# A change to a kernel

A Trainium2 kernel in raw Bass. Each change is traced through the code before it is run; then its result is given, and at the end why.

## The inputs

From the reference program:

~~~python
kernel_name = 'mk_decoder_preln_d1_seqx_r4_0d55a5'
~~~

The reference program's inputs, by name, type and shape:

~~~text
x: float32 [4, 1024, 256]
ctx_1024: float32 [4, 64, 256]
L0_attn_log_A: float32 [256, 64]
L0_attn_B_param: float32 [256, 64]
L0_attn_C_param: float32 [256, 64]
L0_attn_D_param: float32 [256]
L0_attn_log_dt: float32 [256]
L0_attn_ln_gamma: float32 [256]
L0_attn_ln_beta: float32 [256]
L0_attn_W_out: float32 [256, 256]
L0_attn_b_out: float32 [256]
L0_xattn_W_out: float32 [256, 256]
L0_xattn_b_out: float32 [256]
L0_ffn_w1_w: float32 [1024, 256]
L0_ffn_w1_s: float32 [1024]
L0_ffn_w2_w: float32 [1024, 256]
L0_ffn_w2_s: float32 [1024]
L0_ffn_h1_w: float32 [1024, 1024]
L0_ffn_h1_s: float32 [1024]
L0_ffn_h2_w: float32 [1024, 1024]
L0_ffn_h2_s: float32 [1024]
L0_ffn_w3_w: float32 [256, 1024]
L0_ffn_w3_s: float32 [256]
~~~

## The kernel

This version passes the check below. Parts that the changes do not touch are left out, as marked.

~~~python
import numpy as np
import concourse.bass as bass
from concourse import mybir
from contextlib import ExitStack
F32 = mybir.dt.float32
F32R = mybir.dt.float32r
I32 = mybir.dt.int32
ACT = mybir.ActivationFunctionType
ALU = mybir.AluOpType
AX = mybir.AxisListType
P = 128
BATCH, T, DM = 4, 1024, 256
# ... lines 13 to 15 left out
BC = BATCH * CH
TOK = BATCH * T
TILES = TOK // P
KEYS, HEADS, HD = 64, 16, 16
HID = 1024
BLK = 512
NBLK = TOK // BLK
TPB = BLK // P
EPS = 1e-5
DH = DM // P
HC = HID // P
# ... lines 27 to 29 left out
def mixer_program(nc, ctx, a, t):
    def sb(name, shape, dt=F32):
        return ctx.enter_context(nc.sbuf_tensor(name, shape, dt))
    def sem(name):
        return ctx.enter_context(nc.semaphore(name))
    V = sb("V", [P, DM, BC])
    Vf = V[:, :, :].rearrange("p d c -> p (d c)")
    V4 = V[:, :, :].rearrange("p d (b c) -> p d b c", b=BATCH)
    xres = sb("xres", [P, TILES, DM])
# ... lines 39 to 65 left out
    TG = [ring[:, 1024 * k:1024 * (k + 1)] for k in range(2)]
    EE = [ring[:, 1024 * (2 + k):1024 * (3 + k)] for k in range(2)]
    yT = [ring[:, 1024 * k:1024 * (k + 1)] for k in range(2)]
    zb = [ring[:, 1024 * (2 + k):1024 * (3 + k)] for k in range(2)]
    pair = t["pair"]
    coefT = pair[3][:, 0:512]
    alT = pair[3][:, 0:DM]
    wT = pair[3][:, 512:512 + DM]
    hps = [pair[1][:, 512 * k:512 * (k + 1)] for k in range(2)]
    yps = [pair[2][:, 512 * k:512 * (k + 1)] for k in range(2)]
    kps = [pair[3][:, 512 * k:512 * (k + 1)] for k in range(2)]
# ... lines 77 to 82 stand in the diff
    kr_st = [sem(f"kr_st{k}") for k in range(4)]
    kr_pad = sem("kr_pad")
    nm_rdy, stat, aggr, var_rdy, powd, z_rdy, z_g, zt_free = (sem(n) for n in ("nm_rdy", "stat", "aggr", "var_rdy", "powd", "z_rdy", "z_g", "zt_free"))
    w_in = [sem("w_in0"), sem("w_in1")]
    w_t, w_ev = sem("w_t"), sem("w_ev")
    A_in, T_in = [sem("A_in0"), sem("A_in1")], [sem("T_in0"), sem("T_in1")]
    t_mask, e_rdy, g_cp, h_ps, h_scan, dec_rdy = (sem(n) for n in ("t_mask", "e_rdy", "g_cp", "h_ps", "h_scan", "dec_rdy"))
# ... lines 90 to 95 stand in the diff
    awv = a["aW"].rearrange("(c p) k -> p c k", p=P)
    xv = a["x"].rearrange("b t d -> (b t) d").rearrange("(k j p) d -> k p j d", j=4, p=P)
    x1v = x1d.rearrange("(k j p) d -> k p j d", j=4, p=P)
    NW = 3 + HC
    EARLY = 5
    def tg_load(e, g, p):
        e.dma_start(TG[p][0:L, :], bass.AP(t["kr_h"], g * (GRP * L), [[1, L], [1, GRP * L]])).then_inc(T_in[p], 16)
    def al_load(e, g, p):
        e.dma_start(EE[p][0:L, :], bass.AP(t["alS_h"], g * (GRP * N), [[0, L], [1, GRP * N]])).then_inc(A_in[p], 16)
    block = ctx.enter_context(nc.Block())
    @block.sync
    def _(e):
        for v, dst in ((a["logA"], natA), (a["Bp"], natB), (a["Cp"], natC)):
            e.dma_start(dst, v.rearrange("(h p) n -> p h n", p=P)).then_inc(coef_in, 16)
        for h in range(DH):
            e.dma_start(dtc[:, h:h + 1], a["log_dt"][h * P:(h + 1) * P].rearrange("(p o) -> p o", o=1)).then_inc(coef_in, 16)
        for u in range(2):
# ... lines 113 to 118 stand in the diff
        for v, dst in ((a["gamma"], gam), (a["beta"], bet), (a["ab"], bo)):
            e.dma_start(dst[:, :], v.partition_broadcast(P)).then_inc(bc_in, 16)
        e.wait_ge(w_t, 1)
        e.dma_start(stage[:, 0, 0:512].rearrange("p (c k) -> p c k", c=2), awv).then_inc(w_in[0], 16)
        for v in range(2):
            e.wait_ge(w_t, v + 2)
            e.dma_start(stage[:, (1 + v) % 2, :], h1v[v]).then_inc(w_in[(1 + v) % 2], 16)
        for v, c0, n in ((a["s1"], 0, HC), (a["s2"], HC, HC), (a["hs1"], 2 * HC, HC), (a["hs2"], 3 * HC, HC), (a["s3"], 4 * HC, DH)):
            for c in range(n):
                e.dma_start(t["scl"][:, c0 + c:c0 + c + 1], v[c * P:(c + 1) * P].rearrange("(p o) -> p o", o=1)).then_inc(scl_in, 16)
        with e.Fori(0, HC // 2 - 1) as k:
# ... lines 130 to 135 stand in the diff
        e.wait_ge(kr_pad, 16)
        for g in range(2):
            al_load(e, g, g)
            tg_load(e, g, g)
        with e.Fori(1, NGRP // 2) as it:
            for p in range(2):
                e.wait_ge(h_ps, 4 * it + (2 * p - 2))
                al_load(e, 2 * it + p, p)
                e.wait_ge(y_ps, 4 * it + (2 * p - 2))
                tg_load(e, 2 * it + p, p)
        with e.Fori(0, NBLK // 2) as it:
            for p in range(2):
# ... lines 148 to 155 stand in the diff
        e.memset(ident[:, :], 0.0).then_inc(const, 1)
        e.memset(rev[:, :], 0.0).then_inc(const, 1)
        e.memset(ones[:, :], 1.0).then_inc(const, 1)
        e.memset(mhalf[:, :], -0.5).then_inc(const, 1)
        e.iota(esc[:, :], [[0, 1]], base=-L, channel_multiplier=1, allow_small_or_imprecise_dtypes=True).then_inc(const, 1)
        e.wait_ge(const, 5)
        e.affine_select(out=ident[:, :], in_=ident[:, :], compare_op=ALU.not_equal, fill=1.0, base=0,
                        pattern=[[-1, P]], channel_multiplier=1).then_inc(const, 1)
        for h in range(2):
            blk = rev[64 * h:64 * h + 64, 64 * h:64 * h + 64]
            e.wait_ge(const, 6 + h)
# ... lines 167 to 188 left out
        def mask(g, p, turn):
            e.wait_ge(T_in[p], 16 * turn)
            e.sem_inc(step_g, 1)
# ... lines 192 to 204 left out
    def _(e):
# ... lines 206 to 209 left out
        e.activation(a64[:, :], alT[0:N, :], ACT.Exp, scale=-float(L)).then_inc(pk_done, 1)
        for k in range(6):
            e.activation(pk[N:P, k, :], alT[N:P, :], ACT.Exp, scale=-float(2 ** k)).then_inc(pk_done, 1)
        def w_evac(u, dst, src):
            e.wait_ge(w_t, u + 1)
            e.activation(dst, src, ACT.Copy).then_inc(w_ev, 1)
        for u in range(2):
            w_evac(u, t["w1T"][:, :, 512 * u:512 * u + 512].rearrange("p k (c o) -> p c k o", c=4),
                   wps[u][:, :].rearrange("p (c k o) -> p c k o", c=4, k=DH))
        w_evac(2, woT[:, :, :].rearrange("p k (c o) -> p c k o", c=2), wps[0][:, 0:512].rearrange("p (c k o) -> p c k o", c=2, k=DH))
        def h1_evac(v, q):
# ... lines 221 to 226 stand in the diff
        for u in range(8):
            e.wait_ge(k_ps, u + 1)
            if u >= 4:
                e.wait_ge(kr_st[u % 4], 16)
            e.activation(ksb[:, u % 4, :], kps[u % 2], ACT.Copy).then_inc(k_ev, 1)
            if u >= 1:
                row_store(u - 1)
        row_store(7)
        def norm_apply(g):
            e.wait_ge(nm_rdy, g + 1)
            for j in range(4):
                tile = 4 * g + j
                e.wait_ge(zt_free, tile + 1)
                e.activation(zt[:, j, :].unsqueeze(1), xres[:, bass.ds(tile, 1), :], ACT.Identity,
# ... lines 241 to 252 left out
        def entries(g, p):
            e.activation(TG[p][N:P, :], Vf[N:P, bass.ds(g * (GRP * L), GRP * L)], ACT.Copy).then_inc(g_cp, 1)
        def turns(it, half, last):
            for q in range(4):
                o = 4 * it + q
                e.wait_ge(y_ps, o + 1)
                e.activation(Vf[64 * half:64 * half + 64, bass.ds(o * 512 - half * (P * BC), 512)], yps[q % 2][0:L, :], ACT.Copy).then_inc(y_out, 1)
# ... lines 260 to 274 left out
        with e.Fori(0, NBLK // 2) as it:
            for p in range(2):
                e.wait_ge(y_t, 2 * it + (p + 1))
                e.activation(yT[p].rearrange("p (h c t) -> p c h t", h=DH, c=8),
                             pair[p][:, :].rearrange("p (c h t) -> p c h t", c=8, h=DH), ACT.Copy).then_inc(y_tev, 1)
                for j in range(4):
                    tile = 8 * it + (4 * p + j)
                    if j == 0:
                        e.wait_ge(x1_rdy, 2 * it + p)
                    e.activation(zb[p][:, j * DM:(j + 1) * DM].unsqueeze(1), xres[:, bass.ds(tile, 1), :], ACT.Identity,
                                 bias=ng[:, 0, bass.ds(tile, 1)], scale=rs[:, 0, bass.ds(tile, 1)]).then_inc(zb_rdy, 1)
    @block.vector
    def _(e):
# ... lines 288 to 305 left out
        def stats(g, q):
            e.wait_ge(aggr, 4 * g)
            for j in range(4):
                e.bn_stats(st[:, j, :], xres[:, bass.ds(4 * g + j, 1), :].rearrange("p a d -> p (a d)")).then_inc(stat, 1)
            e.wait_ge(stat, 4 * g + 4)
            e.sem_inc(step_v, 1)
# ... lines 312 to 338 left out
        e.memset(zt[:, 0, 0:1], 0.0).then_inc(zt_free, 4)
        e.wait_ge(bc_in, 48)
        e.wait_ge(zt_free, 4)
        stats(1, 1)
        shifts(0, 0)
        with e.Fori(0, TILES // 8 - 1) as k:
            for q in range(2):
                stats(2 * k + (q + 2), q)
                shifts(2 * k + (q + 1), 1 - q)
                to_chunks(2 * k + q)
# ... lines 349 to 354 stand in the diff
        to_chunks(7)
        e.wait_ge(zt_free, TILES + 4)
        for k in range(2):
            e.memset(dec[0:N, k, :].rearrange("p (b c) -> p b c", c=CH)[:, :, 0], 0.0).then_inc(dec0, 1)
        e.wait_ge(dec0, 2)
        e.memset(dec[N:P, 0, 0:1], 0.0).then_inc(x1_rdy, 1)
        with e.Fori(0, DM // OCT // 4) as it:
            for q in range(4):
                o = 4 * it + q
                dv = dec[0:N, q % 2, :].rearrange("p (d b c) -> p d b c", d=OCT, b=BATCH)[:, :, :, 1:CH]
                e.wait_ge(h_scan, o + 1)
                e.tensor_copy(dv, a64[:, bass.ds(OCT * 4 * it + OCT * q, OCT)].unsqueeze(2).unsqueeze(3).to_broadcast([N, OCT, BATCH, CH - 1])).then_inc(dec_rdy, 1)
# ... lines 367 to 372 left out
        with e.Fori(0, NBLK // 2) as it:
            for p in range(2):
# ... lines 375 to 378 left out
                v = xres[:, bass.ds(8 * it + 4 * p, 4), :].rearrange("p j d -> p (j d)")
                e.tensor_tensor(v, v, zb[p], ALU.add).then_inc(x1_rdy, 1)
    @block.tensor
    def _(e):
        e.wait_ge(const, 8)
        e.wait_ge(coef, 9)
        for h in range(DH):
            e.transpose(alT[:, h * P:(h + 1) * P], al2[:, h, :, :].rearrange("p u n -> p (u n)"), ident[:, :])
        for h in range(DH):
            ins = e.transpose(wT[:, h * P:(h + 1) * P], w2d[:, h, :, :].rearrange("p u n -> p (u n)"), ident[:, :])
        ins.then_inc(coef_t, 1)
        def w_transposes(u, ps, srcs):
            for n, src in enumerate(srcs):
                ins = e.transpose(ps[:, n * P:(n + 1) * P], src, ident[:, :])
            ins.then_inc(w_t, 1)
        for u in range(EARLY):
            e.wait_ge(w_in[u % 2], 16 * (u // 2 + 1))
# ... lines 396 to 401 stand in the diff
            if u >= 2:
                e.wait_ge(k_ev, u - 1)
            for q in range(4):
                c = u * 32 + q * 8
                ins = e.matmul(kps[u % 2][32 * q:32 * q + 32, :], ones[N:P, 0:32], Vf[N:P, c * L:(c + 8) * L], start=True, stop=True)
            ins.then_inc(k_ps, 1)
        with e.Fori(0, HC // 2 - 1) as k:
            for q in range(2):
                e.wait_ge(w_in[1 - q], 16 * k + 16 * (3 + q))
                e.wait_ge(w_ev, 2 * k + (q + 4))
# ... lines 412 to 414 left out
        def states(o8, q, first_wait):
            e.wait_ge(*first_wait)
            for c in range(OCT):
                rhs = V4[:, bass.ds(o8 + c, 1), :, 0:CH - 1].rearrange("p a b c -> p (a b) c")
                out = hps[q % 2][0:N, c * BC:(c + 1) * BC].rearrange("p (b c) -> p b c", b=BATCH)[:, :, 1:CH]
# ... lines 420 to 422 left out
        def outputs(o8, q):
            e.sem_inc(step_t, 1)
# ... lines 425 to 429 left out
        def turn(it, last):
            for q in range(4):
# ... lines 432 to 439 left out
                if not (isinstance(it, int) and 4 * it + q < 2):
# ... lines 441 to 454 left out
        def project(i):
# ... lines 456 to 458 left out
            for j in range(TPB):
                for h in range(DH):
                    ins = e.matmul(pair[2 + i % 2][:, j * DM:(j + 1) * DM], yT[i % 2][:, h * BLK + j * P:h * BLK + (j + 1) * P],
                                   woT[:, h, :], start=(h == 0), stop=(h == DH - 1))
            ins.then_inc(pr_ps, 1)
        e.wait_ge(w_ev, NW)
# ... lines 465 to 467 left out
            if i + 1 < NBLK:
                y_transposes(i + 1)
            project(i)
def attention_ffn_program(nc, ctx, a, t):
    def sb(name, shape, dt=F32):
        return ctx.enter_context(nc.sbuf_tensor(name, shape, dt))
    def sem(name):
        return ctx.enter_context(nc.semaphore(name))
    h1 = [sb("h1hi", [P, HC, BLK], F32R), sb("h1lo", [P, HC, BLK], F32R)]
    h2 = [sb("h2hi", [P, HC, BLK], F32R), sb("h2lo", [P, HC, BLK], F32R)]
# ... lines 478 to 492 stand in the diff
    xbo = sb("xbo", [P, DM])
    hmask = sb("hmask", [P, 8])
    st = sb("st2", [P, TPB, 6])
    mv = sb("mv2", [P, TPB, 2])
    lnv = sb("lnv", [P, 3, TPB])
    ve, rs, mh = lnv[:, 0, :], lnv[:, 1, :], lnv[:, 2, :]
    red = sb("red", [P, 3, 2, 8])
    bits = sb("bits", [P, P], I32)
    most = sb("most", [P, 1], I32)
    warm = sb("warm", [P, 2])
# ... lines 503 to 523 stand in the diff
    NW = 5 + HC
    UNITS_AT = [4, 6, 8, 10, 13]
    raw_wide = [a[n].rearrange("(i p) k -> i p k", p=P) for n in ("h1", "h2")]
    raw_narrow = [a["w1"].rearrange("(i p) k -> i p k", p=P), a["w2"].rearrange("(i p) k -> i p k", p=P),
                  a["w3"].rearrange("(i r) (q k) -> i (r q) k", i=NBLK, q=4)]
    sg_flat = sg[:, :, :].rearrange("p a t -> p (a t)")
    CHECK = [10, 11, 12]
    TURN = [2, 5, 8, 11]
    SCORES_AT = [1, 3, 6]
    VALUES_AT = [6, 12]
# ... lines 534 to 545 stand in the diff
            elif u < NW - 1:
                e.dma_start(dst, h2v[u - 4]).then_inc(w_in[u % 2], 16)
# ... lines 548 to 557 stand in the diff
                e.dma_start(vblk[KEYS * d:KEYS * (d + 1), :], a["ctx"][bass.ds(seq, 1)].rearrange("a s d -> (a s) d")).then_inc(S["v_in"], 16)
        def x2_store(j):
            e.wait_ge(S["x2_rdy"], j + 1)
            e.dma_start(blk_rows(x2d, j), x1t[:, :].rearrange("p (j d) -> p j d", j=TPB)).then_inc(S["x2_st"], 16)
        def res_load(i):
            e.wait_ge(S["x2_st"], 16 * i + 16)
            e.wait_ge(S["out_st"], 16 * i)
            e.dma_start(xr[:, :].rearrange("p (j d) -> p j d", j=TPB), blk_rows(x2d, i)).then_inc(S["xr_in"], 16)
        def raw_loads(i):
            for k, src in enumerate(raw_wide):
                e.wait_ge(*((S["v_rdy"], 8 * i + 8) if k == 0 else (S["checked"], 12 * i + 5)))
                e.dma_start(sg_flat, src[bass.ds(i, 1)].rearrange("a p k -> (a p) k")).then_inc(S["raw_in"], 16)
            e.wait_ge(S["checked"], 12 * i + 9)
            for k, src in enumerate(raw_narrow):
                e.dma_start(sg_flat[:, k * DM:(k + 1) * DM], src[bass.ds(i, 1)].rearrange("a p k -> (a p) k")).then_inc(S["raw_in"], 16)
        def out_store(i):
            e.wait_ge(S["fin"], i + 1)
# ... lines 575 to 581 stand in the diff
        with e.Fori(0, NBLK - 2) as i:
            res_load(i)
            raw_loads(i)
            x2_store(i + 1)
            attn_loads(i + 2)
            out_store(i)
        res_load(NBLK - 2)
        raw_loads(NBLK - 2)
        x2_store(NBLK - 1)
        out_store(NBLK - 2)
        res_load(NBLK - 1)
# ... lines 593 to 600 left out
    def _(e):
        e.memset(hmask[:, :], 1.0).then_inc(S["mk"], 1)
        e.memset(mh, -0.5).then_inc(S["mk"], 1)
        e.wait_ge(S["mk"], 2)
        e.affine_select(out=hmask[:, :], in_=hmask[:, :], compare_op=ALU.is_ge, fill=0.0, base=0, pattern=[[-HD, 8]], channel_multiplier=1).then_inc(S["mk"], 1)
        e.wait_ge(S["mk"], 3)
        e.affine_select(out=hmask[:, :], in_=hmask[:, :], compare_op=ALU.is_ge, fill=0.0, base=HD - 1, pattern=[[HD, 8]], channel_multiplier=-1).then_inc(S["mk"], 1)
        e.wait_ge(S["mk"], 4)
# ... lines 609 to 611 left out
        def out_bias(j):
            e.wait_ge(S["nat_rdy"], 8 * j + 4)
            for m in range(TPB):
                v = x1t[:, m * DM:(m + 1) * DM]
                e.tensor_tensor(v, v, xbo[:, :], ALU.add).then_inc(S["x1b"], 1)
        def keys(j):
            e.wait_ge(S["sc_ps"], 4 * j)
            for h in range(DH):
                src = keysT[:, bass.ds(j % NBLK // (T // BLK) * (DH * KEYS) + h * KEYS, KEYS)].unsqueeze(1).to_broadcast([P, 8, KEYS])
                e.tensor_tensor(kblk[:, h * BLK:(h + 1) * BLK].rearrange("p (g k) -> p g k", g=8), src,
                                hmask[:, :].unsqueeze(2).to_broadcast([P, 8, KEYS]), ALU.mult).then_inc(S["k_rdy"], 1)
        def values_clear(j):
            e.wait_ge(S["v_in"], 32 * j + 32)
            for d in range(2):
                e.wait_ge(S["v_rdy2"], 2 * j + d)
                e.sem_inc(S["step_g2"], 1)
                heads = vblk[KEYS * d:KEYS * (d + 1), :].rearrange("p (r g d) -> p r g d", g=2, d=HD)
                e.memset(heads[:, :, 1 - d, :], 0.0).then_inc(S["v_rdy2"], 1)
            e.wait_ge(S["v_rdy2"], 2 * j + 2)
        def body(i, attn):
            if attn:
                rstd(2 * i + 2)
            for m in range(HC - 2):
                e.wait_ge(S["hi"], 24 * i + (m + 1))
                e.tensor_tensor(h1[1][:, m, :], vb[:, m % 2, :], h1[0][:, m, :], ALU.subtract).then_inc(S["lo"], 1)
            if attn:
                values_clear(i + 1)
# ... lines 639 to 645 stand in the diff
        e.wait_ge(S["xbo_in"], 16)
        out_bias(0)
        keys(1)
        rstd(1)
        with e.Fori(0, NBLK - 1) as i:
            body(i, True)
        body(NBLK - 1, False)
    @block.scalar
    def _(e):
        def w_evac(u, dst, src):
            e.wait_ge(S["pw_t"], u + 1)
            e.activation(dst, src, ACT.Copy).then_inc(S["pw_ev"], 1)
        def unit_evac(u):
# ... lines 659 to 661 left out
            elif u < NW - 1:
                dst = w3T[:, :, P * (u - 2):P * (u - 1)] if u < 4 else h2T[:, :, P * (u - 4):P * (u - 3)]
                w_evac(u, dst, src.rearrange("p (k o) -> p k o", k=HC))
# ... lines 665 to 669 left out
        def q_evac(j):
            e.wait_ge(S["nat_t"], 2 * j + 1)
            e.activation(qa[:, :, :].rearrange("p a t -> p (a t)"), pair[3][:, :], ACT.Copy).then_inc(S["t_ev"], 1)
# ... lines 673 to 676 left out
        def turn_evac(j, u):
# ... lines 678 to 681 left out
            e.activation(pT[:, :, first:first + 2 * P].rearrange("p r (b t) -> p b r t", b=2),
                         pair[3][:, :].rearrange("p (b r t) -> p b r t", b=2, r=4), ACT.Copy).then_inc(S["t_ev"], 1)
        def av_evac(j, h):
            e.wait_ge(S["av"], 2 * j + (h + 1))
            e.activation(qa[:, h, :], t_ps[h], ACT.Copy).then_inc(S["t_ev"], 1)
        def z_evac(j):
            e.wait_ge(S["nat_t"], 2 * j + 2)
            e.activation(zT[0][:, :], pair[3][:, :], ACT.Copy).then_inc(S["z_hi"], 1)
        def gated(i, attn):
            for m in range(HC + 1):
                if attn and m == 5:
                    q_evac(i + 1)
                if m < HC:
                    e.wait_ge(S["mm"], 26 * i + (m + 1))
                    e.wait_ge(S["v_rdy"], 8 * i + max(m - 1, 0))
                    e.activation(sg[:, m % 2, :], pair[m % 2][:, 0:512], ACT.Silu, scale=sc1[:, m:m + 1]).then_inc(S["sg_rdy"], 1)
                if m > 0:
                    e.wait_ge(S["v_rdy"], 8 * i + m)
                    e.activation(h1[0][:, m - 1, :], vb[:, (m - 1) % 2, :], ACT.Copy).then_inc(S["hi"], 1)
        def hidden(i, s):
            dst = h2 if s < HC else h1
# ... lines 703 to 706 left out
            e.activation(vb[:, s % 2, :], h_ps[s % 4], ACT.Gelu, scale=sc)
            e.activation(dst[0][:, m, :], h_ps[s % 4], ACT.Gelu, scale=sc).then_inc(S["hi"], 1)
        def out_evac(i, m):
            e.wait_ge(S["mm"], 26 * i + (25 + m))
            e.wait_ge(S["checked"], 12 * i + 13)
            e.activation(sg[:, m, :], h_ps[m], ACT.Copy, scale=sc3[:, m:m + 1]).then_inc(S["o_ev"], 1)
        def body(i, attn):
# ... lines 714 to 720 left out
            for s in range(2 * HC):
                hidden(i, s)
                if attn and s in TURN:
                    u = TURN.index(s)
                    turn_evac(j, u)
                    if u < 3:
                        exp(j, u + 1, turns + (2 * u + 3))
                        table(ACT.Gelu, turns + (2 * u + 4))
                if attn and s in VALUES_AT:
                    av_evac(j, VALUES_AT.index(s))
            out_evac(i, 0)
# ... lines 732 to 739 stand in the diff
        e.wait_ge(S["vb0"], 1)
        for u in range(4):
            unit_evac(UNITS_AT[u])
            exp(0, u, u)
            for w in range(UNITS_AT[u] + 1, UNITS_AT[u + 1]):
                unit_evac(w)
            turn_evac(0, u)
            if u % 2 == 1:
                av_evac(0, u // 2)
        z_evac(0)
        with e.Fori(0, NBLK - 1) as i:
# ... lines 751 to 753 left out
    def _(e):
        e.memset(bits[:, :], 0).then_inc(S["checked"], 1)
        e.memset(warm[:, :], 0.0).then_inc(S["vb0"], 1)
        def stats(n):
            for m in range(TPB):
                e.bn_stats(st[:, m, :], x1t[:, m * DM:(m + 1) * DM]).then_inc(S["stat2"], 1)
            e.wait_ge(S["stat2"], 4 * n + 4)
            e.wait_ge(S["nat_rdy"], 4 * n)
            e.sem_inc(S["step_v2"], 1)
            for m in range(TPB):
# ... lines 764 to 766 left out
        def normed(n):
            e.wait_ge(S["rstd"], n + 1)
            e.wait_ge(S["nat_t"], n)
            for m in range(TPB):
                e.tensor_scalar(nat[:, m, :], x1t[:, m * DM:(m + 1) * DM], mv[:, m, 0:1], rs[:, m:m + 1], ALU.subtract, ALU.mult).then_inc(S["nat_rdy"], 1)
# ... lines 772 to 775 left out
        def spread(k):
            return red[:, k, :, :].unsqueeze(3).to_broadcast([P, 2, 8, KEYS])
# ... lines 778 to 792 left out
        def residual(j):
            e.wait_ge(S["wo_ps"], j + 1)
            e.wait_ge(S["x1b"], 4 * j + 4)
            e.tensor_tensor(x1t[:, :], pair[3][:, :], x1t[:, :], ALU.add).then_inc(S["x2_rdy"], 1)
# ... lines 797 to 800 left out
        def low(i, n, dst):
            e.wait_ge(S["hi"], 24 * i + (n + 1))
            e.tensor_tensor(dst[1][:, n % HC, :], vb[:, n % 2, :], dst[0][:, n % HC, :], ALU.subtract).then_inc(S["lo"], 1)
        def checked(i, k):
            e.wait_ge(S["raw_in"], 80 * i + (16, 32, 80)[k])
            raw = sg_flat.bitcast(I32)
            folds = ((0, 512, 512), (0, 256, 256), (0, P, P)) if k < 2 else ((0, DM, DM), (0, 2 * DM, DM), (0, P, P))
            for n, (to, other, width) in enumerate(folds):
                e.wait_ge(S["checked"], 12 * i + (4 * k + n + 1))
                e.tensor_tensor(raw[:, to:to + width], raw[:, to:to + width], raw[:, other:other + width], ALU.bitwise_or).then_inc(S["checked"], 1)
            e.wait_ge(S["checked"], 12 * i + (4 * k + 4))
            e.tensor_tensor(bits[:, :], bits[:, :], raw[:, 0:P], ALU.bitwise_or).then_inc(S["checked"], 1)
# ... lines 813 to 819 stand in the diff
                e.wait_ge(S["lo"], 24 * i + max(m - 1, 0))
                e.scalar_tensor_tensor(vb[:, m % 2, :], pair[m % 2][:, 512:1024], sc2[:, m:m + 1], sg[:, m % 2, :],
                                       ALU.mult, ALU.mult).then_inc(S["v_rdy"], 1)
                if m == HC - 1:
                    e.wait_ge(S["lo"], 24 * i + m - 1)
                    low(i, m - 1, h1)
                    low(i, m, h1)
                if attn and m == 1:
                    normed(2 * j)
            if attn:
# ... lines 830 to 845 left out
                    checked(i, CHECK.index(s))
            if attn:
                z_lo(j)
            else:
                e.wait_ge(S["checked"], 12 * NBLK + 1)
                e.tensor_scalar(bits[:, :], bits[:, :], 0xFFF, None, ALU.bitwise_and).then_inc(S["folded"], 1)
                e.wait_ge(S["folded"], 1)
                e.tensor_reduce(most[:, :], bits[:, :], AX.X, ALU.max).then_inc(S["folded"], 1)
                e.wait_ge(S["row_in"], 16)
                e.tensor_reduce(t["flag"][:, :], bit_row, AX.X, ALU.max).then_inc(S["flagged"], 1)
# ... lines 856 to 862 stand in the diff
        for u in range(4):
            shifted(0, u)
            normalised(0, u)
            if u < 3:
                maxima(0, u + 1)
        residual(0)
        stats(1)
        normed(1)
        z_lo(0)
        with e.Fori(0, NBLK - 1) as i:
            body(i, True)
# ... lines 874 to 888 stand in the diff
            ins.then_inc(S["pw_t"], 1)
        def turn_nat(n):
            e.wait_ge(S["nat_rdy"], 4 * n + 4)
            for k in range(DH):
                for m in range(TPB):
                    ins = e.transpose(pair[3][:, k * BLK + m * P:k * BLK + (m + 1) * P], nat[:, m, k * P:(k + 1) * P], ident[:, :])
            ins.then_inc(S["nat_t"], 1)
        def turn_q(j):
            e.wait_ge(S["z_lo"], j)
            turn_nat(2 * j)
# ... lines 899 to 901 left out
        def scores(j, u):
            if u == 0:
                e.wait_ge(S["t_ev"], 7 * j + 1)
                e.wait_ge(S["k_rdy"], 2 * j + 2)
                if not isinstance(j, int):
# ... lines 907 to 910 left out
            for b in range(2):
                tile = 2 * (u % 2) + b
                ins = e.matmul(pair[2][:, b * BLK:(b + 1) * BLK], qa[:, h, tile * P:(tile + 1) * P], kblk[:, h * BLK:(h + 1) * BLK], start=True, stop=True)
            ins.then_inc(S["sc_ps"], 1)
        def turn_p(j, u):
            e.wait_ge(S["p_rdy"], 4 * j + (u + 1))
            e.wait_ge(S["t_ev"], 7 * j + (1 + u + u // 2))
            for b in range(2):
                for r in range(4):
                    ins = e.transpose(pair[3][:, b * BLK + r * P:b * BLK + (r + 1) * P], prob[:, b, r * P:(r + 1) * P], ident[:, :])
            ins.then_inc(S["p_t"], 1)
        def values(j, h):
            if h == 0:
                e.wait_ge(S["v_rdy2"], 2 * j + 2)
# ... lines 925 to 929 left out
        def project(j):
            e.wait_ge(S["t_ev"], 7 * j + 7)
            for m in range(TPB):
# ... lines 933 to 935 left out
        def gated(i, m):
# ... lines 937 to 941 left out
            for g, w in enumerate((w1T, w2T)):
                for k in range(DH):
                    for part in range(2):
                        ins = e.matmul(pair[m % 2][:, 512 * g:512 * g + 512], w[:, k, m * P:(m + 1) * P], zT[part][:, k * BLK:(k + 1) * BLK],
# ... lines 946 to 956 left out
        def hidden(i, s):
# ... lines 958 to 963 left out
            product(i, s, h1T if s < HC else h2T, h1 if s < HC else h2, h_ps[s % 4])
# ... lines 965 to 967 left out
        def turn_out(i):
            for k in range(DH):
                e.wait_ge(S["o_ev"], 2 * i + (k + 1))
                for m in range(TPB):
                    ins = e.transpose(pair[2][:, m * DM + k * P:m * DM + (k + 1) * P], sg[:, k, m * P:(m + 1) * P], ident[:, :])
            ins.then_inc(S["o_t"], 1)
        def body(i, attn):
# ... lines 975 to 985 left out
                if attn and s in SCORES_AT:
                    scores(j, SCORES_AT.index(s) + 1)
                if attn and s in VALUES_AT:
                    values(j, VALUES_AT.index(s))
                if attn and s == 13:
                    project(j)
            last(i, 0)
            if attn:
                turn_z(j)
            last(i, 1)
# ... lines 996 to 1002 stand in the diff
            unit_turn(UNITS_AT[u])
            if u < 3:
                scores(0, u + 1)
            for w in range(UNITS_AT[u] + 1, UNITS_AT[u + 1]):
                unit_turn(w)
            turn_p(0, u)
            if u % 2 == 1:
                values(0, u // 2)
        e.wait_ge(S["pw_ev"], NW)
        project(0)
# ... lines 1013 to 1016 left out
def exact_weights_program(nc, ctx, a, t):
    def sb(name, shape, dt=F32):
        return ctx.enter_context(nc.sbuf_tensor(name, shape, dt))
    def sem(name):
        return ctx.enter_context(nc.semaphore(name))
    turned = {"w1": sb("w1X", [P, DH, HID]), "w2": sb("w2X", [P, DH, HID]), "w3": sb("w3X", [P, HC, DM]),
              "h1": sb("h1X", [P, HC, HID]), "h2": sb("h2X", [P, HC, HID])}
    stage = [sb("stageX0", [P, 1024]), sb("stageX1", [P, 1024])]
    ha = sb("haX", [P, HC, BLK])
    hb = sb("hbX", [P, HC, BLK])
    zT = sb("zTX", [P, DH * BLK])
    xt = sb("xtX", [P, TPB * DM])
    nat = sb("natX", [P, TPB, DM])
    sg = sb("sgX", [P, 2, BLK])
    st = sb("stX", [P, TPB, 6])
    mv = sb("mvX", [P, TPB, 2])
    lnv = sb("lnvX", [P, 3, TPB])
    ve, rs, mh = lnv[:, 0, :], lnv[:, 1, :], lnv[:, 2, :]
    pair, ident, scl = t["pair"], t["ident"], t["scl"]
    h_ps = [pair[k // 2][:, 512 * (k % 2):512 * (k % 2) + 512] for k in range(4)]
    sc1, sc2, sch, sc3 = scl[:, 0:8], scl[:, 8:16], (scl[:, 16:24], scl[:, 24:32]), scl[:, 32:34]
    w_in = [sem("xw_in0"), sem("xw_in1")]
    w_t, w_ev, x_in, half, stat, aggr, var_rdy, rstd, nat_rdy, nat_t, z_rdy = (sem("x" + n) for n in (
        "w_t", "w_ev", "x_in", "half", "stat", "aggr", "var_rdy", "rstd", "nat_rdy", "nat_t", "z_rdy"))
    mm, sg_rdy, gate_rdy, act_rdy, o_ev, o_t, fin, out_st, step_v, step_t = (sem("x" + n) for n in (
        "mm", "sg_rdy", "gate_rdy", "act_rdy", "o_ev", "o_t", "fin", "out_st", "step_v", "step_t"))
    def rows(d, i):
        return d.rearrange("(k j p) d -> k p j d", j=TPB, p=P)[bass.ds(i, 1)].rearrange("a p j d -> (a p) j d")
    xt3 = xt[:, :].rearrange("p (j d) -> p j d", j=TPB)
    natural = {n: a[n].rearrange("(u c p) k -> u p c k", c=4, p=P) for n in ("w1", "w2")}
    natural.update({n: a[n].rearrange("(u p) k -> u p k", p=P) for n in ("w3", "h1", "h2")})
    NARROW, WIDE = (("w1", 0), ("w2", 2), ("w3", 4)), (("h1", 6), ("h2", 6 + HC))
    block = ctx.enter_context(nc.Block())
# ... lines 1050 to 1052 left out
    def _(e):
        with e.If(needed(e)):
            for n, base in NARROW:
                for u in range(2):
                    if base > 0:
                        e.wait_ge(w_t, base + u - 1)
                    dst = stage[u][:, :].rearrange("p (c k) -> p c k", c=4) if n != "w3" else stage[u][:, :]
                    e.dma_start(dst, natural[n][u]).then_inc(w_in[u], 16)
            for n, base in WIDE:
                with e.Fori(0, HC // 2) as k:
                    for q in range(2):
                        e.wait_ge(w_t, 2 * k + (base + q - 1))
                        e.dma_start(stage[q][:, :], natural[n][bass.ds(2 * k + q, 1)].rearrange("a p k -> (a p) k")).then_inc(w_in[q], 16)
# ... lines 1066 to 1080 left out
    def _(e):
        with e.If(needed(e)):
            for n, base in NARROW:
                for u in range(2):
                    e.wait_ge(w_t, base + u + 1)
                    if n == "w3":
                        e.activation(turned[n][:, :, P * u:P * (u + 1)], pair[u][:, :].rearrange("p (k o) -> p k o", k=HC), ACT.Copy).then_inc(w_ev, 1)
                    else:
                        e.activation(turned[n][:, :, 512 * u:512 * u + 512].rearrange("p k (c o) -> p c k o", c=4),
                                     pair[u][:, :].rearrange("p (c k o) -> p c k o", c=4, k=DH), ACT.Copy).then_inc(w_ev, 1)
            for n, base in WIDE:
                with e.Fori(0, HC // 2) as k:
                    for q in range(2):
                        e.wait_ge(w_t, 2 * k + (base + q + 1))
                        e.activation(turned[n][:, :, bass.ds(2 * P * k + P * q, P)], pair[q][:, :].rearrange("p (k o) -> p k o", k=HC), ACT.Copy).then_inc(w_ev, 1)
            with e.Fori(0, NBLK) as i:
                e.wait_ge(nat_t, i + 1)
                e.activation(zT[:, :], pair[3][:, :], ACT.Copy).then_inc(z_rdy, 1)
                for m in range(HC):
                    e.wait_ge(mm, 26 * i + (m + 1))
                    e.wait_ge(gate_rdy, 8 * i + max(m - 1, 0))
                    e.activation(sg[:, m % 2, :], pair[m % 2][:, 0:512], ACT.Silu, scale=sc1[:, m:m + 1]).then_inc(sg_rdy, 1)
# ... lines 1103 to 1106 left out
                for m in range(DH):
                    e.wait_ge(mm, 26 * i + (25 + m))
                    e.activation(sg[:, m, :], h_ps[m], ACT.Copy, scale=sc3[:, m:m + 1]).then_inc(o_ev, 1)
    @block.vector
    def _(e):
        with e.If(needed(e)):
            with e.Fori(0, NBLK) as i:
                e.wait_ge(x_in, 16 * i + 16)
                for m in range(TPB):
                    e.bn_stats(st[:, m, :], xt[:, m * DM:(m + 1) * DM]).then_inc(stat, 1)
                e.wait_ge(stat, 4 * i + 4)
                e.sem_inc(step_v, 1)
                for m in range(TPB):
# ... lines 1120 to 1123 left out
                for m in range(TPB):
                    e.tensor_scalar(nat[:, m, :], xt[:, m * DM:(m + 1) * DM], mv[:, m, 0:1], rs[:, m:m + 1], ALU.subtract, ALU.mult).then_inc(nat_rdy, 1)
                for m in range(HC):
                    e.wait_ge(sg_rdy, 8 * i + (m + 1))
                    e.scalar_tensor_tensor(ha[:, m, :], pair[m % 2][:, 512:1024], sc2[:, m:m + 1], sg[:, m % 2, :], ALU.mult, ALU.mult).then_inc(gate_rdy, 1)
# ... lines 1129 to 1131 left out
    def _(e):
        with e.If(needed(e)):
            for n, base in NARROW:
                for u in range(2):
                    e.wait_ge(w_in[u], 8 * base + 16)
                    if base > 0:
                        e.wait_ge(w_ev, base + u - 1)
                    for c in range(HC):
                        ins = e.transpose(pair[u][:, c * P:(c + 1) * P], stage[u][:, c * P:(c + 1) * P], ident[:, :])
                    ins.then_inc(w_t, 1)
            for n, base in WIDE:
                with e.Fori(0, HC // 2) as k:
                    for q in range(2):
                        e.wait_ge(w_in[q], 16 * k + (8 * base + 16))
                        e.wait_ge(w_ev, 2 * k + (base + q - 1))
                        for c in range(HC):
                            ins = e.transpose(pair[q][:, c * P:(c + 1) * P], stage[q][:, c * P:(c + 1) * P], ident[:, :])
# ... lines 1149 to 1154 left out
            with e.Fori(0, NBLK) as i:
                e.wait_ge(nat_rdy, 4 * i + 4)
                for k in range(DH):
                    for m in range(TPB):
                        ins = e.transpose(pair[3][:, k * BLK + m * P:k * BLK + (m + 1) * P], nat[:, m, k * P:(k + 1) * P], ident[:, :])
                ins.then_inc(nat_t, 1)
                for m in range(HC):
# ... lines 1162 to 1168 left out
                    for g, n in enumerate(("w1", "w2")):
                        ins = product(turned[n], lambda k: zT[:, k * BLK:(k + 1) * BLK], m, DH, pair[m % 2][:, 512 * g:512 * g + 512])
# ... lines 1171 to 1184 left out
                for m in range(TPB):
                    for k in range(DH):
                        ins = e.transpose(pair[1][:, m * DM + k * P:m * DM + (k + 1) * P], sg[:, k, m * P:(m + 1) * P], ident[:, :])
                ins.then_inc(o_t, 1)
def decoder_layer(nc, a):
    with ExitStack() as ctx:
        t = {}
        t["ident"] = ctx.enter_context(nc.sbuf_tensor("ident", [P, P], F32))
        t["scl"] = ctx.enter_context(nc.sbuf_tensor("scl", [P, 4 * HC + DH], F32))
        t["pair"] = [ctx.enter_context(nc.psum_tensor(f"pair{k}", [P, 1024], F32)) for k in range(4)]
        t["flag"] = ctx.enter_context(nc.sbuf_tensor("flag", [1, 1], I32))
        kr_h = nc.dram_tensor("kernel_rows", [1, DM * L + L], F32, kind="Internal")
        al_h = nc.dram_tensor("alpha_rows", [DM, N], F32, kind="Internal")
        t["kr_h"], t["kr"], t["alS_h"], t["alS"] = kr_h, kr_h.ap(), al_h, al_h.ap()
        t["flag_col"] = nc.dram_tensor("flag_column", [P, 1], I32, kind="Internal").ap()
        t["x1d"] = nc.dram_tensor("x1_rows", [TOK, DM], F32, kind="Internal").ap()
        t["x2d"] = nc.dram_tensor("x2_rows", [TOK, DM], F32, kind="Internal").ap()
# ... lines 1202 to 1208 stand in the diff
                attention_ffn_program(nc, two, a, t)
        with ExitStack() as three:
            exact_weights_program(nc, three, a, t)
_NAMES = {"x": "x", "ctx_1024": "ctx", "L0_attn_log_A": "logA", "L0_attn_B_param": "Bp", "L0_attn_C_param": "Cp",
          "L0_attn_D_param": "Dp", "L0_attn_log_dt": "log_dt", "L0_attn_ln_gamma": "gamma", "L0_attn_ln_beta": "beta",
          "L0_attn_W_out": "aW", "L0_attn_b_out": "ab", "L0_xattn_W_out": "xW", "L0_xattn_b_out": "xb",
          "L0_ffn_w1_w": "w1", "L0_ffn_w1_s": "s1", "L0_ffn_w2_w": "w2", "L0_ffn_w2_s": "s2", "L0_ffn_h1_w": "h1",
          "L0_ffn_h1_s": "hs1", "L0_ffn_h2_w": "h2", "L0_ffn_h2_s": "hs2", "L0_ffn_w3_w": "w3", "L0_ffn_w3_s": "s3"}
def kernel(**inputs):
    import concourse.bacc as _bacc
    from concourse.bass_utils import run_bass_kernel_spmd as _run
# ... lines 1220 to 1225 left out
    aps["out"] = nc.dram_tensor("out", (BATCH, T, DM), F32, kind="ExternalOutput").ap()
# ... lines 1227 to 1229 left out
~~~

## The check

Each version is built for the chip and then run in the instruction-level simulator with its race detector on. The run must end, and the outputs must be finite and agree with the reference within bounds. A version can fail by a data race, a semaphore race, a deadlock, NaN or inf, wrong values, a read of memory that it has not written, or a refusal by the build. The simulator fills memory that was never written with NaN and refuses most reads of bytes that still belong to an earlier tile.

## Change 1, to the kernel above

~~~diff
--- before.py
+++ after.py
@@ -77,6 +77,8 @@
     wps = [pair[0], pair[2]]
     ident = t["ident"]
     kr, alS, x1d = t["kr"], t["alS"], t["x1d"]
+    ahead_w2 = [t[n][:, :, :].rearrange("p a (c k) -> p (a c) k", c=2) for n in ("vb", "sg")]
+    context = ahead_w2[0][0:KEYS]
     coef_in, bc_in, x_in, d_in, scl_in = (sem(n) for n in ("coef_in", "bc_in", "x_in", "d_in", "scl_in"))
     const, exps, coef, al_st = sem("const"), sem("exps"), sem("coef"), sem("al_st")
     coef_t, pk_done, g_row, k_ps, k_ev, d_add = (sem(n) for n in ("coef_t", "pk_done", "g_row", "k_ps", "k_ev", "d_add"))
@@ -90,6 +92,7 @@
     y_ps, y_out, dec0, ezero = sem("y_ps"), sem("y_out"), sem("dec0"), sem("ezero")
     y_t, y_tev, pr_ps, zb_rdy, zb_b, x1a, x1_rdy = (sem(n) for n in ("y_t", "y_tev", "pr_ps", "zb_rdy", "zb_b", "x1a", "x1_rdy"))
     x1_st = [sem("x1_st0"), sem("x1_st1")]
+    c_in, c_t, c_ev, ahead = sem("c_in"), sem("c_t"), sem("c_ev"), sem("ahead")
     step_v, step_t, step_g = (sem(n) for n in ("step_v", "step_t", "step_g"))
     w1v = a["w1"].rearrange("(u c p) k -> u p c k", c=4, p=P)
     h1v = a["h1"].rearrange("(u p) k -> u p k", p=P)
@@ -113,6 +116,7 @@
             e.dma_start(stage[:, u, :].rearrange("p (c k) -> p c k", c=4), w1v[u]).then_inc(w_in[u], 16)
         for k in range(TILES // 4):
             e.dma_start(xres[:, 4 * k:4 * k + 4, :], xv[k]).then_inc(x_in, 16)
+        e.dma_start(context, a["ctx"].rearrange("b s d -> s b d")).then_inc(c_in, 16)
         e.dma_start(edit[N:N + 1, 0, :], a["Dp"].rearrange("(o d) -> o d", o=1)).then_inc(d_in, 16)
         e.wait_ge(coef, 4)
         e.dma_start(alS.rearrange("(h p) n -> p h n", p=P), al2[:, :, 0, :]).then_inc(al_st, 16)
@@ -130,6 +134,10 @@
             for q in range(2):
                 e.wait_ge(w_t, 2 * k + (q + 4))
                 e.dma_start(stage[:, 1 - q, :], h1v[bass.ds(2 * k + (q + 2), 1)].rearrange("a p k -> (a p) k")).then_inc(w_in[1 - q], 16)
+        w2v = a["w2"].rearrange("(u c p) k -> u p c k", c=4, p=P)
+        e.wait_ge(c_t, 1)
+        for u in range(2):
+            e.dma_start(ahead_w2[u], w2v[u]).then_inc(ahead, 16)
         e.wait_ge(al_st, 16)
         for s in kr_st:
             e.wait_ge(s, 32)
@@ -148,8 +156,11 @@
                 e.wait_ge(x1_rdy, 2 * it + (p + 2))
                 e.dma_start(x1v[bass.ds(2 * it + p, 1)].rearrange("a p j d -> (a p) j d"),
                             xres[:, bass.ds(8 * it + 4 * p, 4), :]).then_inc(x1_st[p], 16)
+        e.wait_ge(x1_st[0], 16)
+        e.dma_start(t["x1t"][:, :].rearrange("p (j d) -> p j d", j=TPB), x1v[0]).then_inc(ahead, 16)
         for s in x1_st:
             e.wait_ge(s, 16 * NBLK // 2)
+        e.wait_ge(ahead, 48)
         e.wait_ge(scl_in, 16 * (4 * HC + DH))
     @block.gpsimd
     def _(e):
@@ -221,6 +232,8 @@
             w_evac(3 + v, t["h1T"][:, :, bass.ds(P * v, P)], wps[1 - q][:, :].rearrange("p (k o) -> p k o", k=HC))
         for v in range(EARLY - 3):
             h1_evac(v, v % 2)
+        e.wait_ge(c_t, 1)
+        e.activation(t["keysT"][:, :], pair[1][:, 0:BATCH * DH * KEYS], ACT.Copy).then_inc(c_ev, 1)
         def row_store(u):
             e.wait_ge(k_ev, u + 1)
             e.dma_start(kr[0, u * 2048:(u + 1) * 2048].rearrange("(q m) -> q m", q=4), ksb[0:P:32, u % 4, :]).then_inc(kr_st[u % 4], 16)
@@ -349,6 +362,7 @@
         shifts(7, 1)
         e.wait_ge(k_ps, 8)
         e.tensor_copy(first, edit[N:N + 1, 1, :]).then_inc(g_row, 1)
+        e.wait_ge(c_ev, 1)
         for k in range(2):
             e.memset(hps[k][0:N, :], 0.0).then_inc(h_scan, 1)
         to_chunks(6)
@@ -396,6 +410,12 @@
             if u >= 2:
                 e.wait_ge(w_ev, u - 1)
             w_transposes(u, wps[u % 2], [stage[:, u % 2, n * P:(n + 1) * P] for n in range(4 if u == 2 else 8)])
+        e.wait_ge(c_in, 16)
+        for b in range(BATCH):
+            for h in range(DH):
+                c = (DH * b + h) * KEYS
+                ins = e.transpose(pair[1][:, c:c + KEYS], context[:, b, h * P:(h + 1) * P], ident[0:KEYS, 0:KEYS])
+        ins.then_inc(c_t, 1)
         e.wait_ge(g_row, 7)
         e.wait_ge(d_add, 2)
         for u in range(8):
@@ -478,15 +498,11 @@
     zT = [sb("zThi", [P, DH * BLK], F32R), sb("zTlo", [P, DH * BLK], F32R)]
     w2T = sb("w2T", [P, DH, HID], F32R)
     w3T = sb("w3T", [P, HC, DM], F32R)
-    x1t = sb("x1t", [P, TPB * DM])
     xr = sb("xr", [P, TPB * DM])
     nat = sb("nat", [P, TPB, DM])
     qa = sb("qa", [P, DH, BLK])
     prob = sb("prob", [P, 2, BLK])
     pT = sb("pT", [P, 4, BLK])
-    vb = sb("vbuf", [P, 2, BLK])
-    sg = sb("sg", [P, 2, BLK])
-    keysT = sb("keysT", [P, BATCH * DH * KEYS])
     kblk = sb("kblk", [P, 2 * BLK])
     vblk = sb("vblk", [P, DM])
     xwoT = sb("xwoT", [P, DH, DM])
@@ -503,21 +519,21 @@
     bit_row = bits[0:1, :]
     pair, ident, scl = t["pair"], t["ident"], t["scl"]
     x1d, x2d = t["x1d"], t["x2d"]
-    w1T, h1T, h2T = t["w1T"], t["h1T"], t["h2T"]
+    w1T, h1T = t["w1T"], t["h1T"]
+    keysT, x1t, vb, sg = (t[n] for n in ("keysT", "x1t", "vb", "sg"))
+    h2T = sb("h2T", [P, HC, HID], F32R)
     stage = [vb[:, :, :].rearrange("p a t -> p (a t)"), sg[:, :, :].rearrange("p a t -> p (a t)")]
-    context = xr[0:KEYS, :].rearrange("p (b d) -> p b d", b=BATCH)
     t_ps = [pair[3][:, 512 * k:512 * (k + 1)] for k in range(2)]
     h_ps = [pair[k // 2][:, 512 * (k % 2):512 * (k % 2) + 512] for k in range(4)]
     sc1, sc2, sch, sc3 = scl[:, 0:8], scl[:, 8:16], (scl[:, 16:24], scl[:, 24:32]), scl[:, 32:34]
     w_in = [sem("pw_in0"), sem("pw_in1")]
-    names = ("pw_t", "pw_ev", "c_in", "xbo_in", "mk", "pc_t", "k_rdy", "v_rdy2", "vb0", "keys_in",
+    names = ("pw_t", "pw_ev", "xbo_in", "mk", "k_rdy", "v_rdy2", "vb0",
              "stat2", "aggr2", "var_rdy", "rstd", "nat_rdy", "nat_t", "x1b", "sc_ps", "mx", "sub", "exped", "summed", "rcp", "p_rdy",
              "p_t", "t_ev", "av", "wo_ps", "x2a", "x2_rdy", "z_hi", "z_lo", "mm", "sg_rdy", "v_rdy", "hi", "lo", "o_ev", "o_t", "fin1", "fin",
              "x1_in", "v_in", "xr_in", "x2_st", "out_st", "step_v2", "step_s2", "raw_in", "checked", "folded", "col_st", "row_in", "flagged", "warm", "step_g2")
     S = {n: sem(n) for n in names}
     def blk_rows(d, i):
         return d.rearrange("(k j p) d -> k p j d", j=TPB, p=P)[bass.ds(i, 1)].rearrange("a p j d -> (a p) j d")
-    w2v = a["w2"].rearrange("(u c p) k -> u p c k", c=4, p=P)
     w3v = a["w3"].rearrange("(u p) k -> u p k", p=P)
     h2v = a["h2"].rearrange("(u p) k -> u p k", p=P)
     xwv = a["xW"].rearrange("(c p) k -> p c k", p=P)
@@ -534,12 +550,8 @@
     block = ctx.enter_context(nc.Block())
     @block.sync
     def _(e):
-        e.dma_start(context, a["ctx"].rearrange("b s d -> s b d")).then_inc(S["c_in"], 16)
         def unit_load(u):
             dst = stage[u % 2]
-            if u < 2:
-                e.dma_start(dst.rearrange("p (c k) -> p c k", c=4), w2v[u]).then_inc(w_in[u % 2], 16)
-                return
             e.wait_ge(S["pw_t"], u - 1)
             if u < 4:
                 e.dma_start(dst, w3v[u - 2]).then_inc(w_in[u % 2], 16)
@@ -548,10 +560,11 @@
             else:
                 e.dma_start(dst[:, 0:512].rearrange("p (c k) -> p c k", c=2), xwv).then_inc(w_in[u % 2], 16)
         def attn_loads(j):
-            e.wait_ge(S["x2_st"], 16 * j)
-            e.sem_inc(S["step_s2"], 1)
-            e.wait_ge(S["nat_rdy"], 8 * j)
-            e.dma_start(x1t[:, :].rearrange("p (j d) -> p j d", j=TPB), blk_rows(x1d, j)).then_inc(S["x1_in"], 16)
+            if not (isinstance(j, int) and j == 0):
+                e.wait_ge(S["x2_st"], 16 * j)
+                e.sem_inc(S["step_s2"], 1)
+                e.wait_ge(S["nat_rdy"], 8 * j)
+                e.dma_start(x1t[:, :].rearrange("p (j d) -> p j d", j=TPB), blk_rows(x1d, j)).then_inc(S["x1_in"], 16)
             e.wait_ge(S["av"], 2 * j)
             seq = j // (T // BLK)
             for d in range(2):
@@ -575,7 +588,7 @@
             e.dma_start(blk_rows(a["out"].rearrange("b t d -> (b t) d"), i), xr[:, :].rearrange("p (j d) -> p j d", j=TPB)).then_inc(S["out_st"], 16)
         attn_loads(0)
         e.dma_start(xbo[:, :], a["xb"].partition_broadcast(P)).then_inc(S["xbo_in"], 16)
-        for u in range(NW):
+        for u in range(2, NW):
             unit_load(u)
         x2_store(0)
         attn_loads(1)
@@ -639,7 +652,6 @@
                 out_bias(i + 1)
                 keys(i + 2)
                 rstd(2 * i + 3)
-        e.wait_ge(S["keys_in"], 1)
         keys(0)
         rstd(0)
         values_clear(0)
@@ -732,8 +744,6 @@
             if attn:
                 z_evac(j)
             out_evac(i, 1)
-        e.wait_ge(S["pc_t"], 1)
-        e.activation(keysT[:, :], pair[3][:, 0:BATCH * DH * KEYS], ACT.Copy).then_inc(S["keys_in"], 1)
         for u in range(UNITS_AT[0]):
             unit_evac(u)
         q_evac(0)
@@ -813,7 +823,7 @@
         def body(i, attn):
             j = i + 1
             if attn:
-                e.wait_ge(S["x1_in"], 16 * j + 16)
+                e.wait_ge(S["x1_in"], 16 * j)
                 stats(2 * j)
             for m in range(HC):
                 e.wait_ge(S["sg_rdy"], 8 * i + (m + 1))
@@ -856,7 +866,6 @@
             e.wait_ge(S["o_t"], i + 1)
             e.wait_ge(S["xr_in"], 16 * i + 16)
             e.tensor_tensor(xr[:, :], pair[2][:, :], xr[:, :], ALU.add).then_inc(S["fin"], 1)
-        e.wait_ge(S["x1_in"], 16)
         stats(0)
         normed(0)
         maxima(0, 0)
@@ -874,15 +883,9 @@
         body(NBLK - 1, False)
     @block.tensor
     def _(e):
-        e.wait_ge(S["c_in"], 16)
-        for b in range(BATCH):
-            for h in range(DH):
-                c = (DH * b + h) * KEYS
-                ins = e.transpose(pair[3][:, c:c + KEYS], context[:, b, h * P:(h + 1) * P], ident[0:KEYS, 0:KEYS])
-        ins.then_inc(S["pc_t"], 1)
         def unit_turn(u):
-            e.wait_ge(w_in[u % 2], 16 * (u // 2 + 1))
             if u >= 2:
+                e.wait_ge(w_in[u % 2], 16 * (u // 2))
                 e.wait_ge(S["pw_ev"], u - 1)
             for n in range(HC if u < NW - 1 else 4):
                 ins = e.transpose(pair[u % 2][:, n * P:(n + 1) * P], stage[u % 2][:, n * P:(n + 1) * P], ident[:, :])
@@ -996,7 +999,6 @@
             turn_out(i)
         for u in range(UNITS_AT[0]):
             unit_turn(u)
-        e.wait_ge(S["keys_in"], 1)
         turn_q(0)
         scores(0, 0)
         for u in range(4):
@@ -1202,7 +1204,10 @@
         with ExitStack() as shared:
             t["w1T"] = shared.enter_context(nc.sbuf_tensor("w1T", [P, DH, HID], F32R))
             t["h1T"] = shared.enter_context(nc.sbuf_tensor("h1T", [P, HC, HID], F32R))
-            t["h2T"] = shared.enter_context(nc.sbuf_tensor("h2T", [P, HC, HID], F32R))
+            t["keysT"] = shared.enter_context(nc.sbuf_tensor("keysT", [P, BATCH * DH * KEYS], F32))
+            t["x1t"] = shared.enter_context(nc.sbuf_tensor("x1t", [P, TPB * DM], F32))
+            t["vb"] = shared.enter_context(nc.sbuf_tensor("vbuf", [P, 2, BLK], F32))
+            t["sg"] = shared.enter_context(nc.sbuf_tensor("sg", [P, 2, BLK], F32))
             with ExitStack() as one:
                 mixer_program(nc, one, a, t)
             with ExitStack() as two:
~~~

### Trace

1. Hunks in order.
- Mixer views: `ahead_w2` over shared `vb` and `sg`, each [128,4,256]; `context` is the first 64 partitions of the `vb` view.
- Semaphores `c_in`, `c_t`, `c_ev`, `ahead`.
- SP: the context load; two `w2` loads after `wait_ge(c_t, 1)`; after the x1 store loop, a load of `x1v[0]` into `x1t` behind `wait_ge(x1_st[0], 16)`; then `wait_ge(ahead, 48)`.
- ScalarE: `keysT` evacuated from `pair[1]` columns 0 to 511, after two h1 evacuations.
- VectorE: `wait_ge(c_ev, 1)` before the memsets of `hps`.
- TensorE: eight context transposes into `pair[1]` after the early weights.
- Attention: `x1t`, `vb`, `sg`, `keysT` become shared and `h2T` local; `c_in`, `pc_t`, `keys_in` go; `x1_in` counts drop by 16; units 0 and 1 are neither loaded nor waited for.

2. Shapes. `vb` is [P,2,512]; `(c k)` with c=2 gives k=256, so the view is [128,4,256]. `a["ctx"]` as `s b d` is [64,4,256], equal to `context`. A transpose of [64,128] against `ident[0:64,0:64]` writes [128,64]. The last start is c=(2*3+1)*64=448, ending at column 512: one bank exactly. `keysT` has 4*2*64=512 columns. The `w2v[u]` shape [128,4,256] matches too. The operands are legal.

3. Space. The mixer gains 2+4+4+4=14 KiB per partition and loses `h2T` at 8*1024*4=32 KiB. The attention program holds the same tensors as before. There is no growth.

4. Can the context transposes meet another user of `pair[1]`? The early weights use `pair[0]` and `pair[2]`, and the k matmuls use `pair[3]`. `hps` is `pair[1]`; its first printed writer is the pair of memsets, now behind `wait_ge(c_ev, 1)`. `c_ev` rises when the ScalarE copy out of `pair[1]` completes, and that copy waits `c_t`. Writer, reader and memset form a chain. The unseen `states` writes to `hps` should follow the memsets through `h_scan`, but their first waits are not printed.

5. Is there a cycle? TensorE does units 0 to 4, then waits `c_in`, whose load SP issued before its `coef` wait. ScalarE waits `c_t` after evacuating units 3 and 4, both of which TensorE finished earlier in its order. VectorE waits `c_ev` after `k_ps` 8. The k matmuls from u=2 need `k_ev`, which ScalarE produces after the keys copy, and that copy needs only `c_t`. SP reaches `wait_ge(c_t, 1)` after its h1 loop, when `c_t` has long been due. No cycle appears.

6. Do the `w2` loads overwrite `context` too soon? `ahead_w2[0]` shares bytes with `context`. The last of the eight transposes carries `c_t`; matmuls complete in program order on TensorE, so `c_t`=1 covers all eight reads. `sg` has no earlier mixer user in the printed lines.

7. The attention counts. `unit_load(2)` waits `pw_t`>=1, so unit 0 has been read. `w_in[0]` then gets its first 16 from u=2, and `unit_turn(2)` waits 16*(2//2)=16; u=3 likewise on `w_in[1]`; u=4 waits 32. `unit_load(4)` waits `pw_t`>=3, so unit 2's load was consumed first, and each semaphore carries one load at a time. `attn_loads(1)` supplies the first `x1_in` 16, and `body(0)` has j=1 and waits 16*1. j=7 waits 112 and the seventh load supplies it. Units 0 and 1 and block 0 rest on `ahead`: 2*16+16=48 is the full total, and SP waits for it inside the mixer block. The dropped `keys_in` waits guarded `pair[3]` and `keysT`, and that work is now in the previous block.

8. The `x1t` load. It reads `x1v[0]` from DRAM. Its writer is the SP store at it=0, p=0, incrementing `x1_st[0]` by 16. NBLK is 4096/512=8, so the loop is it=0..3, p=0..1. `x1_st[0]` receives stores of blocks 0, 2, 4, 6, each worth 16, a total of 64. The question is what has been issued when SP reaches `e.wait_ge(x1_st[0], 16)`. That line stands after the loop, so all four stores on this semaphore have been issued.

9. Is store 0 known complete before store 2 is issued? In the loop SP waits only `x1_rdy`: it=0, p=0 waits 2; it=0, p=1 waits 3; it=1, p=0 waits 4; it=3, p=1 waits 9. `x1_rdy` comes from VectorE adds and one early memset, and those adds depend on `zb` and on PSUM, not on any store landing. No printed wait on `x1_st[0]` stands between the stores. The stores share an issuing queue, but the Trainium skill's DMA page says completion is not FIFO per issuing engine, and that with two DMAs in flight on one semaphore, a wait for 16·(k+1) can pass before DMA k has landed, because a later DMA's early engine increments fill the count.

10. The numbers. Each store covers 128 partitions, so up to 16 SDMA engines each post +1. The value 16 can be made of, say, 12 from block 0 and 4 from block 2. The wait for 16 can therefore be met by different sets of increments. When it passes, some rows of block 0 may still be unwritten in `x1_rows`, and the load of `x1v[0]` reads them.

11. Does a later line close it? `for s in x1_st: e.wait_ge(s, 16 * NBLK // 2)` waits the full 64 on each semaphore, but it comes after the load has been issued. `wait_ge(ahead, 48)` orders the load's end only. The previous use of `x1_st` waited for full totals alone, so the intermediate threshold is new. The gap stays open.

12. Contrast with the two `ahead` DMAs in flight: their only wait is for all 48, which no partial sum meets. `c_in` has one DMA. Those are sound.

13. Weighing. Everything moved between blocks lines up in shape, space and count, so the build and the earlier phases should go through. The one fault is `wait_ge(x1_st[0], 16)` with four unordered stores behind it. In time the first store is probably long finished, so values would likely be right; the defect is in the ordering. The ambiguous wait is met before the DRAM read that depends on it, so a semaphore race is ranked ahead of the data race on `x1_rows`. The forecast is a failure as a semaphore race. The remaining doubt is that the detector may accept the same-queue stores as ordered.

Verdict before the run: it fails with a semaphore race (chance of passing: 22 in 100).

### Result

The version failed with a semaphore race.

~~~text
SemaphoreRace: SP (I-231) waits for semaphore $153 x1_st0 >= 16, which can be met by SP (I-209) (incremented it to 16) and also by SP (I-209) (incremented it to 64): on hardware the wait may pass after either.
~~~

## Trying a fix

Steps 8 to 11 found it: SP's `wait_ge(x1_st[0], 16)`, I-231, races with the looped store I-209, counted to 16 and 64. The wait must demand all four stores, 64, before the load into `x1t`; the load stays inside the mixer.

~~~diff
--- before.py
+++ after.py
@@ -157,5 +157,5 @@
                 e.dma_start(x1v[bass.ds(2 * it + p, 1)].rearrange("a p j d -> (a p) j d"),
                             xres[:, bass.ds(8 * it + 4 * p, 4), :]).then_inc(x1_st[p], 16)
-        e.wait_ge(x1_st[0], 16)
+        e.wait_ge(x1_st[0], 16 * NBLK // 2)
         e.dma_start(t["x1t"][:, :].rearrange("p (j d) -> p j d", j=TPB), x1v[0]).then_inc(ahead, 16)
         for s in x1_st:
~~~

All increments of `x1_st[0]` total 64, so the wait has one way to pass, after every even block's store, block 0 included. The later wait for the same total then holds at once. No cycle arises, since no store depends on the load, and space and other counts stay unchanged. `ahead` still totals 48. The remaining risk is a fault in the attention phases that the first message hid, where some lines are left out. Chance of passing: 90 in 100.

The patched version passed the check.

The pass confirms that 64 on `x1_st[0]` closes the race; the patched version was not run on a chip. The patch cures the fault and keeps the early load. It gives up the load's overlap with the stores of blocks 2, 4 and 6. "The wait must demand all four stores" is too strong: a separate semaphore for block 0's store could serve too.

## Why change 1 failed

The deciding rule is on the Trainium skill's DMA page: a DMA's count comes from up to 16 engines that finish independently, and DMAs in flight on one semaphore can fill each other's count. A part of the total therefore does not name block 0's store, while the full total does.

Before the change, `attn_loads(0)` read block 0 in the attention program, after the mixer's waits for the full total on each `x1_st`.

By the same page a run of the failing version on a chip could give wrong values: the load could read rows of `x1_rows` not yet written (not run).

The trace in hindsight. The forecast before the first run was right, and by the real cause. Steps 8 to 11 decided it.

Step 12 is false where it says "the two `ahead` DMAs in flight": three feed the semaphore, two `w2` loads and the `x1t` load, 3*16=48. Its conclusion holds, since only 48 is waited for.

Step 4 left the first waits of `states` open on unprinted lines. The result settles step 13's doubt: the detector does not take the increments of these same-queue stores on `x1_st[0]` as ordered. The data race on `x1_rows` ranked second there was not reported; the patched version keeps the DRAM read, but starts it only after block 0's store has landed.

To carry over. When a change adds a wait for part of a DMA semaphore's total, look at every DMA on that semaphore that the wait does not count. Each must be ordered after the wait, or after the completion of the DMAs that the wait counts. Otherwise its increments can fill the count, and sharing one issuing queue does not give that order.
